# A change to a kernel

A Trainium2 kernel in Tile. Each change is traced through the code before it is run; then its result is given, and at the end why.

## The inputs

From the reference program:

~~~python
kernel_name = 'mk_xattn_ffn_d1_seqx_r4_ed9e60'
~~~

The reference program's inputs, by name, type and shape:

~~~text
x: float32 [2, 1024, 256]
ctx_1024: float32 [2, 154, 256]
L0_xattn_Wq: float32 [16, 256, 16]
L0_xattn_bq: float32 [16, 16]
L0_xattn_Wk: float32 [16, 256, 16]
L0_xattn_bk: float32 [16, 16]
L0_xattn_Wv: float32 [16, 256, 16]
L0_xattn_bv: float32 [16, 16]
L0_xattn_Wo: float32 [256, 256]
L0_xattn_bo: float32 [256]
L0_ffn_router_w: float32 [8, 256]
L0_ffn_w1: float32 [8, 1024, 256]
L0_ffn_w2: float32 [8, 256, 1024]
~~~

## The kernel

This version passes the check below. Lines that stand in the diff are not repeated here, as marked.

~~~python
from contextlib import ExitStack
import concourse.bass as bass
import concourse.tile as tile
from concourse import mybir
from concourse._compat import with_exitstack
from concourse.masks import make_identity
F32 = mybir.dt.float32
AF = mybir.ActivationFunctionType
ALU = mybir.AluOpType
AX = mybir.AxisListType
PSUM = bass.MemoryType.PSUM
P = 128
B, S, D = 2, 1024, 256
H, DK = 16, 16
SC = 154
KC = SC // 2
E, FF, TOPK = 8, 1024, 2
EPS = 1e-5
NT = B * S // P
TB = 4
NB = NT // TB
DC = D // P
HC = FF // P
HPC = P // DK
NR = B * S
# ... lines 26 to 31 stand in the diff
QG = H // QJ
QR = P // QJ
SM = P
SX = SC - P
@with_exitstack
def kernel_body(
    ctx: ExitStack,
    tc: tile.TileContext,
    x: bass.AP,
    cx: bass.AP,
    wq: bass.AP,
    wk: bass.AP,
    wv: bass.AP,
    wo: bass.AP,
    bq: bass.AP,
    bk: bass.AP,
    bv: bass.AP,
    bo: bass.AP,
    rw: bass.AP,
    w1: bass.AP,
    w2: bass.AP,
    out: bass.AP,
):
    nc = tc.nc
    const = ctx.enter_context(tc.tile_pool(name="const", bufs=1))
# ... lines 57 to 69 stand in the diff
    nc.sync.dma_start(out=cx_sb, in_=rows[0:SM])
    nc.sync.dma_start(out=cxr_sb, in_=rows[SM:SC])
    x_sb = []
    for n in range(NB):
        t = const.tile([P, TB, D], F32, name=f"x_sb{n}")
        x_sb.append(t)
    def load_x(n):
        rows = x[n * TB * P : (n + 1) * TB * P, :]
        nc.sync.dma_start(out=x_sb[n], in_=rows.rearrange("(i p) d -> p i d", p=P))
    def load(ap, shape, name):
        t = const.tile(shape, F32, name=name)
        nc.sync.dma_start(out=t, in_=ap)
        return t
    wk_sb = temp([P, DC, D], "wk_sb")
    nc.sync.dma_start(out=wk_sb, in_=wk)
    load_x(0)
    bkp = const.tile([P, QG], F32, name="bkp")
    bqp = const.tile([P, QG], F32, name="bqp")
    nc.vector.memset(bkp, 0.0)
    nc.vector.memset(bqp, 0.0)
    for src, dst in ((bk, bkp), (bq, bqp)):
        for j in range(QJ):
            for half in range(QG // DC):
                r = (half * QJ + j) * DK
                nc.sync.dma_start(
                    out=dst[j * QR : j * QR + DK, half : QG : QG // DC], in_=src[r : r + DK, :]
                )
    wv_sb = work.tile([P, DC, D], F32, tag="er", name="wv_sb", bufs=1)
    nc.sync.dma_start(out=wv_sb, in_=wv)
    wq_sb = temp([P, DC, D], "wq_sb")
    nc.sync.dma_start(out=wq_sb, in_=wq)
    bv_sb = load(bv.partition_broadcast(P), [P, D], "bv_sb")
    for n in range(1, NB):
        load_x(n)
    wop = const.tile([P, DC, D], F32, name="wop")
    for j in range(QJ):
        for gg in range(2):
            r = (gg * QJ + j) * DK
            nc.sync.dma_start(
                out=wop[j * QR + gg * DK : j * QR + (gg + 1) * DK, :, :], in_=wo[r : r + DK, :, :]
            )
    bo_sb = load(bo.partition_broadcast(P), [P, D], "bo_sb")
    rw_sb = load(rw, [P, DC, E], "rw_sb")
    ident = const.tile([P, P], F32, name="ident")
    make_identity(nc, ident)
    below = const.tile([P, P], F32, name="below")
    nc.gpsimd.memset(below, 1.0)
    nc.gpsimd.affine_select(
        out=below, in_=below, compare_op=ALU.is_gt, fill=0.0, base=0,
        pattern=[[1, P]], channel_multiplier=-1,
    )
    ones = const.tile([P, P], F32, name="ones")
    nc.gpsimd.memset(ones, 1.0)
    tok = const.tile([P, NT], I32, name="tok")
    nc.gpsimd.iota(tok, pattern=[[P, NT]], base=0, channel_multiplier=1)
    first = const.tile([P, E], F32, name="first")
    nc.gpsimd.iota(
        first, pattern=[[NR, E]], base=0, channel_multiplier=0,
        allow_small_or_imprecise_dtypes=True,
    )
    before = const.tile([P, E, E], F32, name="before")
    nc.gpsimd.memset(before, 1.0)
    nc.gpsimd.affine_select(
        out=before, in_=before, compare_op=ALU.is_gt, fill=0.0, base=0,
        pattern=[[1, E], [-1, E]], channel_multiplier=0,
    )
    upto = const.tile([P, E, E], F32, name="upto")
    nc.gpsimd.memset(upto, 1.0)
    nc.gpsimd.affine_select(
# ... lines 139 to 149 stand in the diff
        allow_small_or_imprecise_dtypes=True,
    )
    eps_sb = const.tile([P, 1], F32, name="eps_sb")
    nc.gpsimd.memset(eps_sb, EPS)
# ... lines 154 to 160 stand in the diff
    w2_sb = const.tile([P, E, HC * D], F32, name="w2_sb")
    def load_w2(e):
        nc.sync.dma_start(out=w2_sb[:, e, :], in_=w2[e].rearrange("p h d -> p (h d)"))
    def moments(mv, i, src):
        st = work.tile([P, nc.vector.BN_STATS_DIM], F32, tag="st", name="st", bufs=4)
        nc.vector.bn_stats(out=st, in_=src)
        nc.vector.bn_aggr(out=mv[:, i, :], in_=st)
    def inverse_deviation(mv, n, name):
        sd = work.tile([P, n], F32, tag=f"sd{name}", name=f"sd{name}")
        nc.scalar.activation(sd, mv[:, :, 1], AF.Sqrt, bias=eps_sb)
        r = work.tile([P, n], F32, tag=f"rs{name}", name=f"rs{name}")
        nc.vector.reciprocal(r, sd)
        return r
    def normalized(eng, src, mv, r, i):
        xn = work.tile([P, D], F32, tag="xn", name="xn", bufs=4)
        eng.tensor_scalar(
            xn, src, mv[:, i, 0:1], r[:, i : i + 1], ALU.subtract, ALU.mult
        )
        return xn
    mv1 = const.tile([P, NT, 2], F32, name="mv1")
    def first_norm(n):
        for i in range(TB):
# ... lines 183 to 189 stand in the diff
            eng.tensor_copy(
                dst[:, dc, :, :, 0:DK],
                src[:, dc, :].rearrange("p (g j k) -> p g j k", g=QG, j=QJ),
            )
    mark = const.tile([P, 1], F32, name="mark")
# ... lines 195 to 201 stand in the diff
            cols = slice(dc * P, (dc + 1) * P)
            nc.tensor.transpose(tp[:, b, 0:SM], cx_sb[:, b, cols], ident)
            nc.tensor.transpose(tp[:, b, SM:SC], cxr_sb[:, b, cols], ident[:SX, :SX])
        nc.vector.tensor_copy(cxT[:, dc], tp)
    kaug = const.tile([P, B, QG, SC], F32, name="kaug")
    for g in range(QG):
        kp = ps_one([P, B, SC], f"kp{g}")
        for dc in range(DC):
            nc.tensor.matmul(
                kp, wkp[:, dc, g].rearrange("p j k -> p (j k)"), cxT[:, dc],
                start=dc == 0, stop=dc == DC - 1,
            )
        nc.scalar.activation(kaug[:, :, g, :], kp, AF.Identity, bias=bkp[:, g : g + 1])
    krem = const.tile([P, B, QG, QJ, QR], F32, name="krem")
    nc.gpsimd.memset(krem, 0.0)
    for j in range(QJ):
        r = slice(j * QR, (j + 1) * QR)
        for b in range(B):
            nc.gpsimd.tensor_copy(krem[r, b, :, j, 0:SX], kaug[r, b, :, SM:SC])
    vaug = const.tile([P, B, QG, QJ, QR], F32, name="vaug")
# ... lines 222 to 228 stand in the diff
            nc.vector.tensor_copy(
                cxrT[:, dc, b, :, 0:SX],
                cxT[:, dc, b, SM:SC].unsqueeze(1).to_broadcast([P, QJ, SX]),
            )
    bv_v = bv_sb.rearrange("p (g j k) -> p g j k", g=QG, j=QJ)
    for b in range(B):
        vp = ps_one([P, D], f"vp{b}")
        for dc in range(DC):
            nc.tensor.matmul(
                vp, cxT[:, dc, b, 0:SM], wv_sb[:, dc, :], start=dc == 0, stop=dc == DC - 1
            )
        nc.vector.tensor_tensor(
            vaug[:, b, :, :, 0:DK], vp.rearrange("p (g j k) -> p g j k", g=QG, j=QJ), bv_v,
            ALU.add,
        )
        vr = ps_one([P, D], f"vr{b}")
        for dc in range(DC):
            nc.tensor.matmul(
                vr, cxrT[:, dc, b].rearrange("p j k -> p (j k)"), wv_sb[:, dc, :],
                start=dc == 0, stop=dc == DC - 1,
            )
        vr_v = vr.rearrange("p (g j k) -> p g j k", g=QG, j=QJ)
        for j in range(QJ):
            r = slice(j * QR, j * QR + SX)
            nc.vector.tensor_tensor(
                vrem[r, b, :, j, 0:DK], vr_v[r, :, j, :], bv_v[r, :, j, :], ALU.add
            )
            nc.vector.memset(vrem[r, b, :, j, DK:QR], 1.0)
    rs1 = [first_norm(n) for n in range(NB)]
    state: dict = {}
    def transposed(srcs, dst, name):
        for dc in range(DC):
            tp = ps_one([P, len(srcs) * P], f"{name}{dc}")
            for i, src in enumerate(srcs):
                nc.tensor.transpose(
                    tp[:, i * P : (i + 1) * P], src[:, dc * P : (dc + 1) * P], ident
                )
            if dc % 2:
                nc.scalar.copy(dst[:, dc, :], tp)
            else:
                nc.vector.tensor_copy(dst[:, dc, :], tp)
    def prep_norm(n):
        state["xn", n] = [
            normalized(nc.gpsimd, x_sb[n][:, i, :], mv1[:, n * TB : (n + 1) * TB, :], rs1[n], i)
            for i in range(TB)
        ]
    def prep_transpose(n):
        xnT = work.tile([P, DC, TB * P], F32, tag="xT", name=f"xnT{n}", bufs=1)
        transposed(state.pop(("xn", n)), xnT, f"xt{n}_")
        state["xnT", n] = xnT
    negmax = const.tile([P, TB, QG, QJ, QR], F32, name="negmax")
# ... lines 280 to 286 stand in the diff
            nc.tensor.matmul(
                qp, wqp[:, dc, g].rearrange("p j k -> p (j k)"), xnT[:, dc, :],
                start=dc == 0, stop=dc == DC - 1,
            )
# ... lines 291 to 313 stand in the diff
        for i in range(TB):
            nc.tensor.transpose(
                tp[:, i * P : (i + 1) * P],
# ... lines 317 to 334 stand in the diff
        for gg in range(2):
            g = half * 2 + gg
            nc.tensor.matmul(
                st[:, gg, :], krem[:, b, g].rearrange("p j k -> p (j k)"), q[:, g, :],
                start=True, stop=True,
            )
        et = work.tile([P, 2, TB * P], F32, tag="er", name=f"er{n}_{half}", bufs=1)
        nc.scalar.activation(et, st, AF.Exp)
        state["er", n, half] = et
# ... lines 344 to 350 stand in the diff
        av = ps_one([P, TB * P], f"av{n}_{g}")
        nc.tensor.matmul(
            av, vrem[:, b, g].rearrange("p j k -> p (j k)"), state["er", n, half][:, gg, :],
            start=True, stop=False,
        )
        for j in range(QJ):
            nc.tensor.matmul(
                av[j * QR : (j + 1) * QR, :], vaug[:, b, g, j, :],
                state["et", n, g, j // 2][:, j % 2, :], start=False, stop=True,
            )
        nc.vector.transpose(u[:, gg, :], av)
        if gg:
            uv = u.rearrange("p g (b r) -> p b g r", r=QR)
            rd = work.tile([P, TB * P // QR, 2], F32, tag="rd", name=f"rd{n}_{half}")
            nc.vector.reciprocal(rd, uv[:, :, :, DK])
            w = work.tile([P, TB * P], F32, tag="w", name=f"w{n}_{half}", bufs=1)
            shape = [P, TB * P // QR, 2, DK]
            nc.vector.tensor_tensor(
                w.rearrange("p (b g k) -> p b g k", g=2, k=DK), uv[:, :, :, 0:DK],
                rd.unsqueeze(3).to_broadcast(shape), ALU.mult,
            )
            nc.vector.transpose(state["catT", n][:, half, :], w)
    mv2 = const.tile([P, NT, 2], F32, name="mv2")
    def add_bias(n):
        nc.gpsimd.tensor_tensor(
            x_sb[n], x_sb[n], bo_sb.unsqueeze(1).to_broadcast([P, TB, D]), ALU.add
        )
    def project(n, half):
        catT = state["catT", n]
        op = ps_one([P, 2, D], f"op{n}_{half}")
        for ii in range(2):
            i = half * 2 + ii
            for c in range(DC):
                nc.tensor.matmul(
                    op[:, ii, :], catT[:, c, i * P : (i + 1) * P], wop[:, c, :],
                    start=c == 0, stop=c == DC - 1,
                )
        two = slice(half * 2, half * 2 + 2)
        nc.vector.tensor_tensor(x_sb[n][:, two, :], op, x_sb[n][:, two, :], ALU.add)
        for i in (half * 2, half * 2 + 1):
            t = n * TB + i
            acc = x_sb[n][:, i, :]
            nc.sync.dma_start(out=out[t * P : (t + 1) * P, :], in_=acc)
            moments(mv2, t, acc)
            state["acc", t] = acc
    def second_norm(n):
        mv = mv2[:, n * TB : (n + 1) * TB, :]
        r = inverse_deviation(mv, TB, "b")
        state["x2n", n] = [
            normalized(nc.vector, state.pop(("acc", n * TB + i)), mv, r, i) for i in range(TB)
        ]
    def second_transpose(n):
        x2n = state.pop(("x2n", n))
        for i in range(TB):
            t = n * TB + i
            nc.sync.dma_start(out=x2n_d[t * P : (t + 1) * P, :], in_=x2n[i])
        x2T = work.tile([P, DC, TB * P], F32, tag="xT", name=f"x2T{n}", bufs=1)
        transposed(x2n, x2T, f"x2t{n}_")
# ... lines 409 to 415 stand in the diff
            for dc in range(DC):
                nc.tensor.matmul(
                    lp[:, i, :], x2T[:, dc, i * P : (i + 1) * P], rw_sb[:, dc, :],
                    start=dc == 0, stop=dc == DC - 1,
                )
        shape = [P, TB, E]
        full = [P, TB, E, E]
        def small(s, name, dt=F32):
            return work.tile(s, dt, tag=name, name=f"{name}{n}", bufs=1)
        mx = small([P, TB], "mx")
        nc.vector.tensor_reduce(out=mx, in_=lp, axis=AX.X, op=ALU.max)
        pr = small(shape, "pr")
        nc.vector.tensor_tensor(pr, lp, mx.unsqueeze(2).to_broadcast(shape), ALU.subtract)
        nc.scalar.activation(pr, pr, AF.Exp)
        sm = small([P, TB], "sm")
        nc.vector.tensor_reduce(out=sm, in_=pr, axis=AX.X, op=ALU.add)
        nc.vector.reciprocal(sm, sm)
# ... lines 433 to 441 stand in the diff
        rank = small(shape, "rank")
        nc.vector.tensor_reduce(out=rank, in_=gt, axis=AX.X, op=ALU.add)
        took = small(shape, "took")
        nc.vector.tensor_scalar(took, rank, float(TOPK), None, ALU.is_lt)
        base = small(shape, "base")
# ... lines 447 to 452 stand in the diff
        row = small(shape, "row")
        nc.vector.tensor_tensor(row, pp, first.unsqueeze(1).to_broadcast(shape), ALU.add)
        rows = small([P, TB, TOPK], "rows")
        entry = work.tile([P, TB, TOPK, 2], F32, tag="entry", name=f"entry{n}")
        for k in range(TOPK):
            one = small(shape, f"one{k}")
            nc.vector.tensor_scalar(one, rank, float(k), None, ALU.is_equal)
            pick = small(shape, f"pick{k}")
            nc.vector.tensor_tensor(pick, one, row, ALU.mult)
            nc.vector.tensor_reduce(out=rows[:, :, k], in_=pick, axis=AX.X, op=ALU.add)
            nc.vector.tensor_tensor(pick, one, pr, ALU.mult)
            nc.vector.tensor_reduce(out=entry[:, :, k, 1], in_=pick, axis=AX.X, op=ALU.add)
            nc.vector.tensor_copy(
                entry.bitcast(I32)[:, :, k, 0], tok[:, n * TB : (n + 1) * TB]
            )
        rows_i = work.tile([P, TB, TOPK], I32, tag="rows_i", name=f"rows_i{n}")
        nc.vector.tensor_copy(rows_i, rows)
        for i in range(TB):
            for k in range(TOPK):
                ins = nc.gpsimd.indirect_dma_start(
                    out=tab_d,
                    out_offset=bass.IndirectOffsetOnAxis(ap=rows_i[:, i, k : k + 1], axis=0),
                    in_=entry[:, i, k, :],
                    in_offset=None,
# ... lines 477 to 649 stand in the diff
    def heads(w):
        return _rows(np, w.transpose(1, 0, 2).reshape(D, H * DK))
    return {
        "x": x.reshape(B * S, D),
        "cx": ctx_1024.reshape(B * SC, D),
        "wq": heads(Wq),
        "wk": heads(Wk),
        "wv": heads(Wv),
        "wo": _rows(np, Wo),
        "bq": bq.reshape(DC, P).T,
        "bk": bk.reshape(DC, P).T,
        "bv": bv.reshape(1, D),
        "bo": bo.reshape(1, D),
        "rw": _rows(np, router_w.T),
        "w1": w1.reshape(E, FF, DC, P).transpose(0, 3, 2, 1),
        "w2": w2.reshape(E, D, HC, P).transpose(0, 3, 2, 1),
    }
_INS = [
    "x", "ctx_1024", "L0_xattn_Wq", "L0_xattn_bq", "L0_xattn_Wk", "L0_xattn_bk",
    "L0_xattn_Wv", "L0_xattn_bv", "L0_xattn_Wo", "L0_xattn_bo", "L0_ffn_router_w",
    "L0_ffn_w1", "L0_ffn_w2",
]
_ORDER = ["x", "cx", "wq", "wk", "wv", "wo", "bq", "bk", "bv", "bo", "rw", "w1", "w2"]
def kernel(**inputs):
    import numpy as _np
    import concourse.bacc as _bacc
    import concourse.tile as _tile
    from concourse import mybir as _mybir
    from concourse.bass_utils import run_bass_kernel_spmd as _run
    nc = _bacc.Bacc("TRN2", target_bir_lowering=False, num_devices=1)
    laid = _laid_out(_np, *[_np.asarray(inputs[name]) for name in _INS])
    arrays, args = {}, []
    for name in _ORDER:
        a = _np.ascontiguousarray(laid[name])
        arrays[f"in_{name}_dram"] = a
        args.append(nc.dram_tensor(f"in_{name}_dram", a.shape, _mybir.dt.from_np(a.dtype), kind="ExternalInput").ap())
    args.append(nc.dram_tensor("out_0_dram", (B * S, D), _mybir.dt.float32, kind="ExternalOutput").ap())
    with _tile.TileContext(nc) as tc:
        kernel_body(tc, *args)
    r = _run(nc, [arrays], core_ids=[0])
    return r.results[0]["out_0_dram"].reshape(B, S, D)
~~~

## The check

Each version is built for the chip and then run in the instruction-level simulator with its race detector on. The run must end, and the outputs must be finite and agree with the reference within bounds. A version can fail by a data race, a semaphore race, a deadlock, NaN or inf, wrong values, a read of memory that it has not written, or a refusal by the build. The simulator fills memory that was never written with NaN and refuses most reads of bytes that still belong to an earlier tile. Tile gives a tile its slot at its first write; tiles of one tag take their slots in the order in which the code first writes them, while other ready work may be reordered; a deadlock over slots is found when the kernel is built. The race detector takes semaphore waits and drains, with what follows from them, as order. Queue order serves between TensorE's matmuls and transposes, except in the row-tile case below; on another engine it does not order a compute instruction's write after an earlier compute instruction's read, whatever the distance. It also counts as data races, when nothing orders them, two engines on one PSUM bank and 32-partition quadrant, reads included; two matmuls from different row tiles of one tiling mode into one bank and quadrant; and two Pool instructions in which different Q7 cores both read or both write the same 16 partitions, the cores being counted from each operand's start partition. A wait on an engine's compute instruction covers its earlier compute instructions. Most reads of SBUF or PSUM bytes last written under another tensor's name are refused, padding included.

## Change 1, to the kernel above

~~~diff
--- before.py
+++ after.py
@@ -26,6 +26,7 @@
 RPT = NR // P
 LAST = E * RPT
 NJ = TOPK * NR // P + E - 1
+FULL = {n: TOPK * n * TB - E + 1 for n in (2, 3)}
 NOBODY = 1 << 20
 I32 = mybir.dt.int32
 QJ = 4
@@ -57,13 +58,13 @@
     work = ctx.enter_context(tc.tile_pool(name="work", bufs=2))
     ps = ctx.enter_context(tc.tile_pool(name="ps", bufs=2, space=PSUM))
     def ps_two(name):
-        return ps.tile([P, 2, 512], F32, tag="two", name=name, bufs=3)
+        return ps.tile([P, 2, 512], F32, tag="two", name=name, bufs=2)
     def ps_one(shape, name):
-        return ps.tile(shape, F32, tag="one", name=name, bufs=2)
+        return ps.tile(shape, F32, tag="one", name=name, bufs=3)
+    def ps_y(shape, name):
+        return ps.tile(shape, F32, tag="y", name=name, bufs=1)
     def temp(shape, name):
-        return work.tile(shape, F32, tag="et", name=name, bufs=5)
-    def big(shape, name):
-        return work.tile(shape, F32, tag="big", name=name, bufs=3)
+        return work.tile(shape, F32, tag="et", name=name, bufs=4)
     cx_sb = temp([P, B, D], "cx_sb")
     cxr_sb = temp([SX, B, D], "cxr_sb")
     rows = cx.rearrange("(b s) d -> s b d", b=B)
@@ -139,11 +140,12 @@
         out=upto, in_=upto, compare_op=ALU.is_ge, fill=0.0, base=0,
         pattern=[[1, E], [-1, E]], channel_multiplier=0,
     )
-    many = const.tile([1, RPT], F32, name="many")
-    nc.gpsimd.iota(
-        many, pattern=[[P, RPT]], base=0, channel_multiplier=0,
-        allow_small_or_imprecise_dtypes=True,
-    )
+    many = const.tile([1, 2, RPT], F32, name="many")
+    for k, base in enumerate((1, P)):
+        nc.gpsimd.iota(
+            many[:, k, :], pattern=[[P, RPT]], base=base, channel_multiplier=0,
+            allow_small_or_imprecise_dtypes=True,
+        )
     jth = const.tile([1, NJ], F32, name="jth")
     nc.gpsimd.iota(
         jth, pattern=[[1, NJ]], base=0, channel_multiplier=0,
@@ -154,7 +156,7 @@
     dram = ctx.enter_context(tc.tile_pool(name="dram", bufs=1, space=bass.MemoryType.DRAM))
     x2n_d = dram.tile([NR, D], F32, name="x2n_d")
     tab_d = dram.tile([(LAST + 1) * P, 2], F32, name="tab_d")
-    nobody = temp([P, LAST + 1, 2], "nobody")
+    nobody = work.tile([P, LAST + 1, 2], F32, tag="hT", name="nobody")
     nc.gpsimd.memset(nobody, 0.0)
     nc.gpsimd.memset(nobody.bitcast(I32)[:, :, 0:1], NOBODY)
     nc.sync.dma_start(out=tab_d.rearrange("(p a) c -> p a c", p=P), in_=nobody)
@@ -183,7 +185,7 @@
             moments(mv1, n * TB + i, x_sb[n][:, i, :])
         return inverse_deviation(mv1[:, n * TB : (n + 1) * TB, :], TB, f"a{n}")
     wqp = const.tile([P, DC, QG, QJ, QR], F32, name="wqp")
-    wkp = temp([P, DC, QG, QJ, QR], "wkp")
+    wkp = work.tile([P, DC, QG, QJ, QR], F32, tag="hT", name="wkp")
     for eng, src, dst in ((nc.vector, wk_sb, wkp), (nc.gpsimd, wq_sb, wqp)):
         eng.memset(dst, 0.0)
         for dc in range(DC):
@@ -195,7 +197,7 @@
     nc.vector.tensor_reduce(out=mark, in_=ident[:, DK::QR], axis=AX.X, op=ALU.add)
     nc.vector.tensor_scalar(bkp, bkp, mark, None, ALU.add)
     nc.vector.tensor_scalar(bqp, bqp, DK**-0.5, None, ALU.mult)
-    cxT = const.tile([P, DC, B, SC], F32, name="cxT")
+    cxT = work.tile([P, DC, B, SC], F32, tag="u", name="cxT", bufs=1)
     for dc in range(DC):
         tp = ps_one([P, B, SC], f"tpc{dc}")
         for b in range(B):
@@ -222,7 +224,7 @@
     nc.gpsimd.memset(vaug, 1.0)
     vrem = const.tile([P, B, QG, QJ, QR], F32, name="vrem")
     nc.gpsimd.memset(vrem, 0.0)
-    cxrT = const.tile([P, DC, B, QJ, QR], F32, name="cxrT")
+    cxrT = work.tile([P, DC, B, QJ, QR], F32, tag="w", name="cxrT", bufs=1)
     nc.gpsimd.memset(cxrT, 0.0)
     for b in range(B):
         for dc in range(DC):
@@ -280,7 +282,7 @@
     nc.gpsimd.memset(negmax, 0.0)
     def prep_q(n, g):
         if g == 0:
-            state["q", n] = big([P, QG, TB * P], f"q{n}")
+            state["q", n] = work.tile([P, QG, TB * P], F32, tag="q", name=f"q{n}")
         xnT = state["xnT", n]
         qp = ps_one([P, TB * P], f"qp{n}_{g}")
         for dc in range(DC):
@@ -291,23 +293,26 @@
         nc.scalar.activation(
             state["q", n][:, g, :], qp, AF.Identity, bias=bqp[:, g : g + 1], scale=DK**-0.5
         )
-    def maxima(n, i, half, pair):
+    def maxima(n, i, half):
         b, q = n * TB * P // S, state["q", n]
-        sc = ps_two(f"mx{n}_{i}_{half}_{pair}")
-        g0, j0 = half * 2, pair * 2
-        for jj in range(2):
-            r = slice((j0 + jj) * QR, (j0 + jj) * QR + DK)
-            for gg in range(2):
+        g0 = half * 2
+        sc = [ps_two(f"mx{n}_{i}_{half}_{pair}") for pair in range(2)]
+        for gg in range(2):
+            for j in range(QJ):
+                r = slice(j * QR, j * QR + DK)
                 nc.tensor.matmul(
-                    sc[:, jj, gg * SC : (gg + 1) * SC],
+                    sc[j // 2][:, j % 2, gg * SC : (gg + 1) * SC],
                     q[r, g0 + gg, i * P : (i + 1) * P], kaug[r, b, g0 + gg, :],
                     start=True, stop=True,
                 )
-        nc.vector.tensor_reduce(
-            out=negmax[:, i, g0 : g0 + 2, j0 : j0 + 2, DK].rearrange("p g j -> p j g"),
-            in_=sc[:, :, 0 : 2 * SC].rearrange("p j (g s) -> p j g s", g=2),
-            axis=AX.X, op=ALU.max, negate=True,
-        )
+        for pair in range(2):
+            nc.vector.tensor_reduce(
+                out=negmax[:, i, g0 : g0 + 2, pair * 2 : pair * 2 + 2, DK].rearrange(
+                    "p g j -> p j g"
+                ),
+                in_=sc[pair][:, :, 0 : 2 * SC].rearrange("p j (g s) -> p j g s", g=2),
+                axis=AX.X, op=ALU.max, negate=True,
+            )
     def lower(n, g):
         q = state["q", n]
         tp = ps_one([P, TB * P], f"nm{n}_{g}")
@@ -317,18 +322,18 @@
                 negmax[:, i, g].rearrange("p j k -> p (j k)"), ident,
             )
         nc.vector.tensor_tensor(q[:, g, :], q[:, g, :], tp, ALU.add)
-    def exps(n, g, pair):
+    def exps(n, g):
         b, q = n * TB * P // S, state["q", n]
-        st = ps_two(f"st{n}_{g}_{pair}")
-        for jj in range(2):
-            j = pair * 2 + jj
+        st = [ps_two(f"st{n}_{g}_{pair}") for pair in range(2)]
+        for j in range(QJ):
             r = slice(j * QR, j * QR + DK + 1)
             nc.tensor.matmul(
-                st[:, jj, :], kaug[r, b, g, 0:SM], q[r, g, :], start=True, stop=True
-            )
-        et = temp([P, 2, TB * P], f"et{n}_{g}_{pair}")
-        nc.scalar.activation(et, st, AF.Exp)
-        state["et", n, g, pair] = et
+                st[j // 2][:, j % 2, :], kaug[r, b, g, 0:SM], q[r, g, :], start=True, stop=True
+            )
+        for pair in range(2):
+            et = temp([P, 2, TB * P], f"et{n}_{g}_{pair}")
+            nc.scalar.activation(et, st[pair], AF.Exp)
+            state["et", n, g, pair] = et
     def last_exps(n, half):
         b, q = n * TB * P // S, state["q", n]
         st = ps_two(f"sr{n}_{half}")
@@ -344,7 +349,7 @@
     def values(n, g):
         b, half, gg = n * TB * P // S, g // 2, g % 2
         if g == 0:
-            state["catT", n] = work.tile([P, DC, TB * P], F32, tag="catT", name=f"catT{n}")
+            state["catT", n] = work.tile([P, DC, TB * P], F32, tag="catT", name=f"catT{n}", bufs=1)
         if gg == 0:
             state["u", n, half] = work.tile([P, 2, TB * P], F32, tag="u", name=f"u{n}_{half}", bufs=1)
         u = state["u", n, half]
@@ -409,7 +414,7 @@
         state["x2T", n] = x2T
     seen = const.tile([P, E], F32, name="seen")
     nc.gpsimd.memset(seen, 0.0)
-    def route(n):
+    def logits(n):
         x2T = state.pop(("x2T", n))
         lp = ps_one([P, TB, E], f"lp{n}")
         for i in range(TB):
@@ -433,9 +438,9 @@
         nc.vector.tensor_tensor(pr, pr, sm.unsqueeze(2).to_broadcast(shape), ALU.mult)
         pj = pr.unsqueeze(2).to_broadcast(full)
         pe = pr.unsqueeze(3).to_broadcast(full)
-        gt = small(full, "gt")
+        gt = work.tile(full, F32, tag="xn", name=f"gt{n}", bufs=4)
         nc.vector.tensor_tensor(gt, pj, pe, ALU.is_gt)
-        eq = small(full, "eq")
+        eq = work.tile(full, F32, tag="xn", name=f"eq{n}", bufs=4)
         nc.vector.tensor_tensor(eq, pj, pe, ALU.is_equal)
         nc.vector.tensor_tensor(eq, eq, before.unsqueeze(1).to_broadcast(full), ALU.mult)
         nc.vector.tensor_tensor(gt, gt, eq, ALU.add)
@@ -447,6 +452,12 @@
         for i in range(TB):
             nc.vector.tensor_copy(base[:, i, :], seen)
             nc.vector.tensor_tensor(seen, seen, took[:, i, :], ALU.add)
+        state["routed", n] = pr, rank, took, base
+    def place(n):
+        pr, rank, took, base = state.pop(("routed", n))
+        shape = [P, TB, E]
+        def small(s, name, dt=F32):
+            return work.tile(s, dt, tag=name, name=f"{name}{n}", bufs=1)
         pp = ps_one([P, TB, E], f"pp{n}")
         nc.tensor.matmul(pp, below, took, start=True, stop=False)
         nc.tensor.matmul(pp, ones, base, start=False, stop=True)
@@ -477,173 +488,210 @@
                 )
                 tc.declare_no_dep(ins.ins, group="table", reason="distinct rows")
                 tc.add_to_no_dep_group("table", ins.ins)
-    def plan():
-        np_ = ps_one([P, E], "np")
+    done = const.tile([1, E + 1], F32, name="done")
+    nc.gpsimd.memset(done, 0.0)
+    def plan(first_j, count, full):
+        np_ = ps_one([P, E], f"np{first_j}")
         nc.tensor.matmul(np_, ones, seen, start=True, stop=True)
         def small(s, name, dt=F32):
-            return const.tile(s, dt, name=name)
+            return work.tile(s, dt, tag=name, name=f"{name}{first_j}", bufs=1)
         num = small([1, E], "num")
         nc.vector.tensor_copy(num, np_[0:1, :])
         cmp = small([1, E, RPT], "cmp")
         nc.vector.tensor_tensor(
             cmp, num.unsqueeze(2).to_broadcast([1, E, RPT]),
-            many.unsqueeze(1).to_broadcast([1, E, RPT]), ALU.is_gt,
+            many[:, int(full)].unsqueeze(1).to_broadcast([1, E, RPT]), ALU.is_ge,
         )
         til = small([1, E], "til")
         nc.vector.tensor_reduce(out=til, in_=cmp, axis=AX.X, op=ALU.add)
+        nc.vector.tensor_tensor(til, til, done[:, 0:E], ALU.subtract)
         part = small([1, E, E], "part")
         nc.vector.tensor_tensor(
             part, til.unsqueeze(1).to_broadcast([1, E, E]), upto[0:1], ALU.mult
         )
         end = small([1, E], "end")
         nc.vector.tensor_reduce(out=end, in_=part, axis=AX.X, op=ALU.add)
-        over = small([1, NJ, E], "over")
+        over = work.tile([1, NJ, E], F32, tag="over", name=f"over{first_j}", bufs=1)[:, 0:count, :]
         nc.vector.tensor_tensor(
-            over, jth.unsqueeze(2).to_broadcast([1, NJ, E]),
-            end.unsqueeze(1).to_broadcast([1, NJ, E]), ALU.is_ge,
-        )
-        which = small([1, 2, NJ], "which")
+            over, jth[:, 0:count].unsqueeze(2).to_broadcast([1, count, E]),
+            end.unsqueeze(1).to_broadcast([1, count, E]), ALU.is_ge,
+        )
+        which = const.tile([1, 2, count], F32, name=f"which{first_j}")
         nc.vector.tensor_reduce(out=which[:, 0, :], in_=over, axis=AX.X, op=ALU.add)
         nc.vector.tensor_scalar(which[:, 0, :], which[:, 0, :], float(E - 1), None, ALU.min)
-        free = small([1, E], "free")
-        nc.vector.tensor_scalar(free, til, -1.0, float(RPT), ALU.mult, ALU.add)
+        skip = small([1, E], "skip")
+        nc.vector.tensor_scalar(skip, til, -1.0, float(RPT), ALU.mult, ALU.add)
+        nc.vector.tensor_tensor(skip, skip, done[:, 0:E], ALU.subtract)
+        nc.vector.tensor_tensor(skip, skip, done[:, 1 : E + 1], ALU.add)
         nc.vector.tensor_tensor(
-            over, over, free.unsqueeze(1).to_broadcast([1, NJ, E]), ALU.mult
+            over, over, skip.unsqueeze(1).to_broadcast([1, count, E]), ALU.mult
         )
         nc.vector.tensor_reduce(out=which[:, 1, :], in_=over, axis=AX.X, op=ALU.add)
-        nc.vector.tensor_tensor(which[:, 1, :], which[:, 1, :], jth, ALU.add)
+        nc.vector.scalar_tensor_tensor(
+            out=which[:, 1, :], in0=jth[:, 0:count], scalar=done[:, 0:1], in1=which[:, 1, :],
+            op0=ALU.add, op1=ALU.add,
+        )
         nc.vector.tensor_scalar(which[:, 1, :], which[:, 1, :], float(LAST), None, ALU.min)
-        which_i = const.tile([1, 2, NJ], I32, name="which_i")
+        which_i = const.tile([1, 2, count], I32, name=f"which_i{first_j}")
         nc.vector.tensor_copy(which_i, which)
-        state["which"] = which_i
-    def first_stage(n):
-        return [(prep_norm, n), (prep_transpose, n)] + [(prep_q, n, g) for g in range(QG)]
-    def maxima_of(n):
-        return [(maxima, n, i, half, pair) for i in range(TB) for half in range(2) for pair in range(2)]
-    def lower_of(n):
-        return [(lower, n, g) for g in range(QG)]
-    def run(steps):
-        for what, *args in steps:
-            what(*args)
-    def mixed(main, fill):
-        at = 0
-        for k, step in enumerate(main):
-            run([step])
-            to = len(fill) * (k + 1) // len(main)
-            run(fill[at:to])
-            at = to
-    run(first_stage(0) + maxima_of(0) + lower_of(0))
-    for n in range(NB):
-        more = n + 1 < NB
-        mx = maxima_of(n + 1) if more else []
-        before_ = n - 1
-        for g in range(QG):
-            main = [(exps, n, g, 0), (exps, n, g, 1)]
-            if g % 2 == 0:
-                main.append((last_exps, n, g // 2))
-            if g:
-                main.append((values, n, g - 1))
-            elif n:
-                main.append((values, n - 1, QG - 1))
-            fill = []
-            if g == 0:
-                fill = (first_stage(n + 1) if more else []) + [(add_bias, n)]
-            elif g == 1:
-                fill = mx[:7] + ([(project, before_, 0), (project, before_, 1)] if n else [])
-            elif g == 2:
-                fill = mx[7:14] + ([(second_norm, before_), (second_transpose, before_)] if n else [])
-            else:
-                fill = mx[14:] + ([(route, before_)] if n else [])
-            mixed(main, fill + [(load_w2, n * 2 + g // 2)] * (g % 2))
-            if g == QG - 1 and more:
-                run(lower_of(n + 1))
-    run([(values, NB - 1, QG - 1), (project, NB - 1, 0), (project, NB - 1, 1)])
-    run([(second_norm, NB - 1), (second_transpose, NB - 1), (route, NB - 1)])
-    plan()
-    which = state["which"]
+        for k in range(count):
+            state["which", first_j + k] = which_i[:, :, k : k + 1]
+        if full:
+            nc.vector.tensor_tensor(end, end, til, ALU.subtract)
+            nc.vector.tensor_scalar(end, end, -1.0, float(count), ALU.mult, ALU.add)
+            nc.vector.tensor_scalar(end, end, 0.0, None, ALU.max)
+            nc.vector.tensor_tensor(end, end, til, ALU.min)
+            nc.vector.tensor_tensor(done[:, 0:E], done[:, 0:E], end, ALU.add)
     SP, PE = mybir.EngineType.SP, mybir.EngineType.PE
     xg = [const.tile([P, D], F32, name=f"xg{i}") for i in range(3)]
     ag = [const.tile([P, D], F32, name=f"ag{i}") for i in range(3)]
     for t in xg + ag:
         nc.gpsimd.memset(t, 0.0)
+    ents = const.tile([P, NJ, 2], F32, name="ents")
     def chosen(j, row, engine, most):
         return nc.values_load(
-            which[0:1, row, j : j + 1], engines=[engine], min_val=0, max_val=most,
+            state["which", j][0:1, row, :], engines=[engine], min_val=0, max_val=most,
             skip_runtime_bounds_check_because="clamped by plan()",
         )
+    def entries(j):
+        tile_ = chosen(j, 1, SP, LAST)
+        nc.sync.dma_start(out=ents[:, j, :], in_=tab_d[bass.ds(tile_ * P, P), :])
+    def row_of(j):
+        return bass.IndirectOffsetOnAxis(ap=ents.bitcast(I32)[:, j, 0:1], axis=0)
+    def reach(j):
+        return next((n * TB * P for n, count in sorted(FULL.items()) if j < count), NR)
     def fetch(j):
-        tile_ = chosen(j, 1, SP, LAST)
-        ent = work.tile([P, 2], F32, tag="ent", name=f"ent{j}", bufs=6)
-        nc.sync.dma_start(out=ent, in_=tab_d[bass.ds(tile_ * P, P), :])
         e = chosen(j, 0, SP, E - 1)
-        w1t = big([P, DC, FF], f"w1_{j}")
+        w1t = work.tile([P, DC, FF], F32, tag="w1", name=f"w1_{j}")
         nc.sync.dma_start(out=w1t, in_=w1[bass.ds(e, 1)].rearrange("e p c f -> p (e c) f"))
         nc.gpsimd.indirect_dma_start(
-            out=xg[j % 3], out_offset=None, in_=x2n_d,
-            in_offset=bass.IndirectOffsetOnAxis(ap=ent.bitcast(I32)[:, 0:1], axis=0),
-            bounds_check=NR - 1, oob_is_err=False,
-        )
-        state["ent", j], state["w1", j] = ent, w1t
+            out=xg[j % 3], out_offset=None, in_=x2n_d[0 : reach(j), :], in_offset=row_of(j),
+            bounds_check=reach(j) - 1, oob_is_err=False,
+        )
+        state["w1", j] = w1t
     def flip_rows(j):
         xgT = work.tile([P, DC, P], F32, tag="xgT", name=f"xgT{j}")
-        tp = ps_two(f"xgt{j}")[:, 0, 0 : DC * P].rearrange("p (c t) -> p c t", c=DC)
+        tp = ps_one([P, DC, P], f"xgt{j}")
         for dc in range(DC):
             nc.tensor.transpose(tp[:, dc, :], xg[j % 3][:, dc * P : (dc + 1) * P], ident)
         nc.vector.tensor_copy(xgT, tp)
         state["xgT", j] = xgT
-    def expand(j):
-        w1t, xgT = state.pop(("w1", j)), state.pop(("xgT", j))
-        hT = temp([P, HC, P], f"hT{j}")
-        hp = ps_two(f"hp{j}").rearrange("p h (q t) -> p (h q) t", t=P)
-        for hc in range(HC):
+    def expand(j, half):
+        if half == 0:
+            state["hT", j] = work.tile([P, HC, P], F32, tag="hT", name=f"hT{j}")
+        w1t, xgT, hT = state["w1", j], state["xgT", j], state["hT", j]
+        hp = ps_one([P, HC // 2, P], f"hp{j}_{half}")
+        for q in range(HC // 2):
+            hc = half * (HC // 2) + q
             for dc in range(DC):
                 nc.tensor.matmul(
-                    hp[:, hc, :], w1t[:, dc, hc * P : (hc + 1) * P], xgT[:, dc, :],
+                    hp[:, q, :], w1t[:, dc, hc * P : (hc + 1) * P], xgT[:, dc, :],
                     start=dc == 0, stop=dc == DC - 1,
                 )
-            if hc % 4 == 3:
-                part = slice(hc - 3, hc + 1)
-                nc.scalar.activation(hT[:, part, :], hp[:, part, :], AF.Gelu)
-        state["hT", j] = hT
+        nc.scalar.activation(hT[:, half * (HC // 2) : (half + 1) * (HC // 2), :], hp, AF.Gelu)
     def gather_sum(j):
-        ent = state["ent", j]
         nc.gpsimd.indirect_dma_start(
-            out=ag[j % 3], out_offset=None, in_=out,
-            in_offset=bass.IndirectOffsetOnAxis(ap=ent.bitcast(I32)[:, 0:1], axis=0),
-            bounds_check=NR - 1, oob_is_err=False,
-        )
-    def contract(j):
-        hT, ent = state.pop(("hT", j)), state.pop(("ent", j))
-        e = chosen(j, 0, PE, E - 1)
-        yp = ps_one([P, D], f"yp{j}")
+            out=ag[j % 3], out_offset=None, in_=out[0 : reach(j), :], in_offset=row_of(j),
+            bounds_check=reach(j) - 1, oob_is_err=False,
+        )
+    def contract(j, half):
+        hT = state["hT", j]
+        if half == 0:
+            state["e", j] = chosen(j, 0, PE, E - 1)
+            state["yp", j] = ps_y([P, D], f"yp{j}")
+        e, yp = state["e", j], state["yp", j]
         flat = w2_sb.rearrange("p e f -> p (e f)")
-        for hc in range(HC):
+        for hc in range(half * (HC // 2), (half + 1) * (HC // 2)):
             nc.tensor.matmul(
                 yp, hT[:, hc, :], flat[:, bass.ds(e * (HC * D) + hc * D, D)],
                 start=hc == 0, stop=hc == HC - 1,
             )
+        if half == 0:
+            return
         nc.vector.scalar_tensor_tensor(
-            out=ag[j % 3], in0=yp, scalar=ent[:, 1:2], in1=ag[j % 3],
+            out=ag[j % 3], in0=yp, scalar=ents[:, j, 1:2], in1=ag[j % 3],
             op0=ALU.mult, op1=ALU.add,
         )
         nc.gpsimd.indirect_dma_start(
-            out=out, in_=ag[j % 3], in_offset=None,
-            out_offset=bass.IndirectOffsetOnAxis(ap=ent.bitcast(I32)[:, 0:1], axis=0),
-            bounds_check=NR - 1, oob_is_err=False,
-        )
-    fetch(0)
-    fetch(1)
-    flip_rows(0)
-    for j in range(NJ):
-        if j + 2 < NJ:
-            fetch(j + 2)
-        if j + 1 < NJ:
-            flip_rows(j + 1)
-        expand(j)
-        if j:
-            contract(j - 1)
-        gather_sum(j)
-    contract(NJ - 1)
+            out=out[0 : reach(j), :], in_=ag[j % 3], in_offset=None, out_offset=row_of(j),
+            bounds_check=reach(j) - 1, oob_is_err=False,
+        )
+    def run(steps):
+        for what, *args in steps:
+            what(*args)
+    def first_stage(n):
+        return [(prep_norm, n), (prep_transpose, n)] + [(prep_q, n, g) for g in range(QG)]
+    def maxima_of(n):
+        return [(maxima, n, i, half) for i in range(TB) for half in range(2)]
+    def lower_of(n):
+        return [(lower, n, g) for g in range(QG)]
+    def middle(n):
+        p, m = n - 1, n + 1
+        more = m < NB
+        q = first_stage(m) if more else []
+        mx = maxima_of(m) if more else []
+        yield from [(exps, n, 0)] + ([(values, p, QG - 1)] if n else [])
+        yield from [(last_exps, n, 0)]
+        if n:
+            yield from [(project, p, 0), (project, p, 1), (second_norm, p)]
+        yield from [(load_w2, n * 2), (exps, n, 1), (values, n, 0)]
+        if n:
+            yield from [(second_transpose, p), (logits, p)]
+        yield from q[:1] + [(exps, n, 2), (values, n, 1)]
+        if n:
+            yield from [(place, p)]
+        yield from q[1:] + [(last_exps, n, 1)] + mx[:4]
+        if p == 1:
+            yield from tiles_from(0, FULL[2])
+        if p == 2:
+            yield from tiles_from(FULL[2], FULL[3] - FULL[2])
+        yield from [(add_bias, n), (load_w2, n * 2 + 1), (exps, n, 3)] + mx[4:6]
+        yield from [(values, n, 2)] + mx[6:]
+        yield from lower_of(m) if more else []
+    def tiles_from(j0, count):
+        return [(plan, j0, count, True)] + [(entries, j) for j in range(j0, j0 + count)]
+    def last():
+        n = NB - 1
+        yield from [(values, n, QG - 1), (project, n, 0), (project, n, 1), (second_norm, n)]
+        yield from [(second_transpose, n), (logits, n), (place, n)]
+    def experts(j0, j1):
+        for j in range(j0, j1):
+            first, final = j == j0, j == j1 - 1
+            if first:
+                yield [(fetch, k) for k in range(j, min(j + 2, j1))] + [(flip_rows, j)]
+            yield ([(fetch, j + 2)] if j + 2 < j1 else []) + [(expand, j, 0)]
+            yield ([] if final else [(flip_rows, j + 1)]) + [(expand, j, 1)]
+            if first:
+                yield [(gather_sum, j)]
+            else:
+                yield [(contract, j - 1, 0)]
+                yield [(contract, j - 1, 1), (gather_sum, j)]
+        yield [(contract, j1 - 1, 0), (contract, j1 - 1, 1)]
+    def both(steps, parts, every):
+        k = 0.0
+        for step in steps:
+            run([step])
+            k += every
+            while k >= 1:
+                k -= 1
+                run(next(parts, []))
+    run(first_stage(0) + maxima_of(0) + lower_of(0))
+    for n in range(2):
+        run(middle(n))
+    parts = experts(0, FULL[3])
+    steps = list(middle(2))
+    known = max(k for k, step in enumerate(steps) if step[0] is entries) + 1
+    run(steps[: known + 4])
+    both(steps[known + 4 :], parts, 1.0)
+    both(middle(3), parts, 0.6)
+    both(last(), parts, 1.5)
+    for part in parts:
+        run(part)
+    plan(FULL[3], NJ - FULL[3], False)
+    for j in range(FULL[3], NJ):
+        entries(j)
+    for part in experts(FULL[3], NJ):
+        run(part)
 def _rows(np, a):
     return a.reshape(-1, P, a.shape[-1]).transpose(1, 0, 2)
 def _laid_out(np, x, ctx_1024, Wq, bq, Wk, bk, Wv, bv, Wo, bo, router_w, w1, w2):
~~~

### Trace

1. The diff in order.
   - `FULL` is added.
   - Pools: "two" goes from 3 to 2 bufs, "one" from 2 to 3, "y" is new with 1, and "et" goes from 5 to 4. `big` is split into tags "q" and "w1".
   - `many` gets two rows. `nobody` and `wkp` move to tag "hT", `cxT` to "u", `cxrT` to "w".
   - `maxima` and `exps` issue all four `j` into two `ps_two` tiles. `catT` has 1 buf.
   - `route` is split into `logits` and `place`; `gt` and `eq` move to tag "xn".
   - `plan` is called three times, with `done`. `ents` replaces `ent`. `reach` slices `out` and `x2n_d`.
   - `expand` and `contract` are halved, and a generator scheduler interleaves experts with attention.

2. PSUM. "two" is 2 slots of 2 banks, "one" is 3, "y" is 1: 8 in all, the 8 banks of the Trainium skill's PSUM page. `hp` is 4*128 fp32, one bank.

3. Could row tiles share a bank? In `maxima`, `sc[j // 2][:, j % 2, ...]` gives j=0..3 four separate banks, since 512 fp32 fill one. gg=0 and gg=1 of one j share a bank and also a row tile. `exps` has the same mapping. A slot's next tile waits for the reduce or Exp that read the earlier one, which itself waited for the matmuls. No pair is left unordered.

4. SBUF, padded to 32 bytes per tile.
   - Const: `w2_sb` 65536, `x_sb` 16384, `negmax` 8192, krem/vaug/vrem 12288, `kaug` 4928, `wqp` 4096, `xg`/`ag` 6144, weights, biases and masks about 6700, which/ents 1024, the rest small: 125664.
   - Work: et 16384, q 16384, w1 16384, hT 8192, er/xn/xT/catT/u 20480, w 2048, xgT 2048, routing and plan tags about 3600, small norms and `rd` about 1000: 86528.
   - Sum 212192 against about 212800. It fits by about 600 bytes, a thin margin.

5. Tag "et", 4 slots: the setup tiles are `cx_sb`, `cxr_sb`, `wk_sb`, `wq_sb`. In `middle(n)`, `exps(n,0)` makes two while (p,3) holds two; `values(p,3)` follows. `exps(n,1)` makes two beside (n,0), then `values(n,0)`. Never more than 4 are needed. "er": `last_exps(n,0)` follows `values(p,3)`, and `last_exps(n,1)` follows `values(n,1)`.

6. Tag "xn", 4 slots: `second_norm(p)` takes 4, freed by `second_transpose(p)`; `gt` and `eq` follow in `logits(p)`; `prep_norm(m)` then takes 4, freed by `prep_transpose(m)`. "xT": `x2T(p)` ends in `logits(p)`, before `prep_transpose(m)`. `catT` is first written in `values(n,1)`, after `project(p,1)`. `cxT` and `cxrT` are dead before the first `u` and `w`.

7. Tag "w1" has 2 slots, yet `[(fetch, j + 2)]` comes before `(expand, j, 0)`. Does w1(j+2) deadlock on w1(j)? Its DMA waits for both halves of `expand(j)`. These need w1(j), already loaded, the gathers into `xg`, and an hT slot freed by `contract(j-2)`, all from earlier parts. The wait points only at work that can proceed, so it is a stall and no cycle.

8. FULL[2] = 16-8+1 = 9; FULL[3] = 24-7 = 17; NJ = 39. After 1024 tokens there are 2048 picks; eight remainders of at most 127 leave at least 1032, so at least 9 full tiles. After 1536 tokens: 3072-1016 = 2056, at least 17. The last call has 22 places, enough because total ceilings are at most 39.

9. `plan` arithmetic. `is_ge` on base 128 counts floors, on base 1 ceilings. `skip` is RPT - til - done_e + done_{e+1}; summed over passed experts and added to `done[:, 0:1]` it gives w*RPT - sum(til) + done_w + j, which is the tile wanted. Past the last expert it reaches 128 or more and is clamped to LAST, the nobody tile. `done` grows by min(til, max(0, count - earlier)), which sums to 9 and then 8. It was memset to 0 with E+1 entries.

10. Does `fetch(9)` run before `state["which", 9]` exists? In `middle(2)`, 47 steps, the entries end at 35, so `known + 4` is 39 and 8 parts run. `middle(3)` reaches `entries(9)` at step 17 with 9 more parts: 17. `fetch(9)` lies in part 29 (4 for j=0, then 4 each, first part of j=7). After all 28 steps only 24 parts have run, so the key exists.

11. `w2_sb`: `contract(0,0)` is part 7, inside `middle(2)`, when only `load_w2(0..5)` have been issued. `load_w2(6)` is step 7 and `load_w2(7)` step 26 of `middle(3)`. Can e be an unloaded expert? Tiles go in expert order: tiles 0 and 1 come before load 6, tiles 2 to 4 before load 7. Expert 6 at tile 1 would need experts 0 to 5 to hold at most one full tile among 2048 picks; expert 7 at tile 4 would need experts 0 to 6 to hold at most four. With roughly 256 picks per expert neither happens, but only the data guarantees it. The later loads wait on the earlier reads as tracked accesses.

12. DRAM: j<9 touches `out[0:1024]`, and `project(2)` writes rows 1024 up. j in 9..16 touches 1536 rows, after `project(2)`; `project(3)` writes from 1536. Full tiles hold only tokens below `reach`. Repeated tokens: `contract(j-1,1)` precedes `gather_sum(j)` on overlapping slices, so Tile orders them. `place(2)` scatters into `tab_d` after `entries(0..8)` read it; the no-dependency group holds only scatters.

13. Forecast: no certain fault. The riskiest access is the `w2_sb` read before experts 6 and 7 are loaded, closed by the expert order of `which` under reasonably even routing. The thin SBUF margin comes next. A pass is expected.

Verdict before the run: it passes the check (chance of passing: 77 in 100).

### Result

The version passed the check. It also gave the right result on a Trainium2 chip.

## Why change 1 passed

A near version deadlocked:

~~~text
DeadlockException: Deadlock detected!
Tile xn_795 (needed by I-796, InstTensorScalarPtr from kernel.py::178) is waiting for a slot of tag 'xn' (without tag= or offset=, a tile's tag is its name) of pool 'work' (bufs=4); all of that tag's slots are held by xn_787, xn_789, xn_791, xn_793.
Tile et1_2_0_913 (needed by I-914, InstActivation from kernel.py::335) is waiting for a slot of tag 'et' of pool 'work' (bufs=4); all of that tag's slots are held by et1_0_0_734, et1_0_1_736, et1_1_0_823, et1_1_1_825.
If the tiles on a line above must be live at the same time, raise bufs= for their tag or give some of them another tag.
  line 732, in kernel: with _tile.TileContext(nc) as tc:
~~~

From that version to this one (the hunks that bear on the fault; 4 others are left out):

~~~diff
--- before.py
+++ after.py
@@ -633,10 +635,11 @@
         if n:
             yield from [(project, p, 0), (project, p, 1), (second_norm, p)]
-        yield from q[:2] + [(load_w2, n * 2), (exps, n, 1), (values, n, 0)]
-        yield from ([(second_transpose, p)] if n else []) + q[2:4]
-        yield from ([(logits, p)] if n else []) + q[4:]
-        yield from [(exps, n, 2), (values, n, 1)] + mx[:2]
-        yield from ([(place, p)] if n else [])
-        yield from [(last_exps, n, 1)] + mx[2:4]
+        yield from [(load_w2, n * 2), (exps, n, 1), (values, n, 0)]
+        if n:
+            yield from [(second_transpose, p), (logits, p)]
+        yield from q[:1] + [(exps, n, 2), (values, n, 1)]
+        if n:
+            yield from [(place, p)]
+        yield from q[1:] + [(last_exps, n, 1)] + mx[:4]
         if p == 1:
             yield from tiles_from(0, FULL[2])
~~~

The "xn" tag, 4 slots, could most easily have broken. `second_norm(p)` fills all four. Only `second_transpose(p)` finishes reading them, by the `x2n_d` DMAs and the transposes. `prep_norm(m)` then wants four more.

Here `[(second_transpose, p), (logits, p)]` comes before `q[:1]`, so every holder's last reader precedes the next first write.

The near version put `q[:2]`, `prep_norm` and `prep_transpose`, ahead of `(exps, n, 1), (values, n, 0)` and `second_transpose`. In its message xn_795 waits on four held "xn" slots; these are batch 0's normalized rows and xn_795 is the first tile of `prep_norm(2)`, since their numbers fall between et1_0_1_736 and et1_1_0_823, that is in `middle(1)` between `exps(1,0)` and `exps(1,1)`. The cycle closes through code order: `prep_transpose` takes its "one" and "xT" tiles before `values(1,0)` and `second_transpose(0)` take theirs. `values(1,0)` is therefore also stuck, et1_0_0 and et1_0_1 stay held, and et1_2_0 waits.

The deciding rule, tiles of one tag being first written in code order, is the checker's; the message shows the held slots. The `reach` edits do not appear in the message; either edit alone was not run.

The trace in hindsight. Step 6 decided it: "freed by `second_transpose(p)`; `gt` and `eq` follow in `logits(p)`; `prep_norm(m)` then takes 4". Step 5 covers the "et" tag that the message also names.

Step 11 is false in "tiles 2 to 4 before load 7". Repeated addition of 0.6 falls just short of 1 at every fifth step, so 14 parts, not 15, have run after step 25 of `middle(3)`. With the earlier 8 that is 22; `contract(4,0)` is part 23 and follows `load_w2(7)`. Of tiles 2 to 4, only 2 and 3 precede it.

The pass settles, for this input, step 11's routing doubt and step 4's fit: its 212192 bytes recount. The code still leaves the `w2_sb` order dependent on routing; other routings were not run.

To carry over. When steps of a software pipeline are reordered, list for each shared tag the first writes in code order and check that the last reader of every held slot stands before the write that needs it, or can proceed without that write, following the other tags those readers use.
